# A change to a kernel

A Trainium2 kernel in raw Bass. Each change is traced through the code before it is run; then its result is given, and at the end why.

## The inputs

From the reference program:

~~~python
kernel_name = 'mk_cond_resid_d2_seqx_r2_4dc504'
~~~

The reference program's inputs, by name, type and shape:

~~~text
x: float32 [8, 1024, 512]
itok_B_0_8: int32 [8]
condB_tauraws: float32 [8]
cond_256: float32 [8, 128]
condB_bn2: float32 [8]
cond_1024: float32 [8, 512]
L0_cond_W1: float32 [10, 512, 128]
L0_cond_b1: float32 [10, 128]
L0_cond_W2: float32 [10, 128, 512]
L0_cond_b2: float32 [10, 512]
L0_cond_gamma: float32 [10, 512]
L0_cond_beta: float32 [10, 512]
L1_cond_tau_ctx: float32 []
L1_cond_Wg: float32 [512, 1024]
L1_cond_bg: float32 [512]
L1_cond_Wn1: float32 [128, 512]
L1_cond_bn1: float32 [128]
L1_cond_Wsoma: float32 [512, 512]
L1_cond_bsoma: float32 [512]
L1_cond_Wtemp: float32 [512, 512]
L1_cond_btemp: float32 [512]
L1_cond_Wout: float32 [512, 512]
L1_cond_gamma: float32 [512]
L1_cond_beta: float32 [512]
~~~

## The kernel

This version passes the check below. Parts that the changes do not touch are left out, as marked.

~~~python
import concourse.bass as bass
from concourse import mybir
from contextlib import ExitStack
P = 128
BATCHES, SEQ, C = 8, 1024, 512
A = 128
D = 8
LANGS = 10
TOK = 512
TILES = BATCHES * SEQ // TOK
NB = TOK // P
NC = C // P
L = 32
NI = P // L
NQ = 4
NH = D // NQ
SPANS = TOK // L
LEVELS = 10
EPS = 1e-5
HC = C // 2
PIECES = NB * NH * 2
AT_DBITS = 0
AT_DMASK = AT_DBITS + 5 * L
AT_QBITS = AT_DMASK + L
AT_QMASK = AT_QBITS + 5 * 32
AT_TBITS = AT_QMASK + 32
AT_RBITS = AT_TBITS + 5 * L
AT_IMASK = AT_RBITS + 5
BITS = AT_IMASK + NI
AL_JD, AL_Q, AL_ROW, AL_CTX = 0, 1, 3, 11
ALS = 12
def cond_resid_kernel(nc, x, xc, ids, w1, w2, b1, b2, g0, be0, wg, wn1, wsoma, wtemp, wout, wn2,
                      bg, g1, be1, cols, taus, bn2, blend, eye, bits, out):
    F = mybir.dt.float32
    R = mybir.dt.float32r
    ALU = mybir.AluOpType
    ACT = mybir.ActivationFunctionType
    AX = mybir.AxisListType
    out_tiles = out.rearrange("b (h t) c -> (b h) t c", t=TOK)
    ctx = ExitStack()
    with ctx:
        def sb(name, shape, dt=F):
            return ctx.enter_context(nc.sbuf_tensor(name, shape, dt))
        def bank(name):
            return ctx.enter_context(nc.psum_tensor(name, [P, 512], F))
        def sem(name):
            return ctx.enter_context(nc.semaphore(name))
        Wg = [sb(f"Wg_{p}", [P, 2 * NC, C], R) for p in ("hi", "lo")]
        Wn1 = [sb(f"Wn1_{p}", [P, NC, A], R) for p in ("hi", "lo")]
        Wsoma = [sb(f"Wsoma_{p}", [P, NC, C], R) for p in ("hi", "lo")]
        Wtemp = [sb(f"Wtemp_{p}", [P, NC, C], R) for p in ("hi", "lo")]
        Wout = sb("Wout", [P, NC, C])
        Wn2 = sb("Wn2", [P, D])
        bg_row = sb("bg_row", [P, C])
        gamma1_row = sb("gamma1_row", [P, C])
        beta1_row = sb("beta1_row", [P, C])
        bn2_row = sb("bn2_row", [P, D])
        col = sb("col", [P, 9])
        lang = sb("lang", [1, BATCHES], mybir.dt.int32)
# ... lines 60 to 65 left out
        ident = sb("ident", [P, P])
# ... lines 67 to 73 left out
        x_t = grep[0]
        xT = grep[1]
        x1_back = grep[1]
        hid = sb("hid", [P, TOK])
        x1 = [sb(f"x1_{n}", [P, NB, C]) for n in range(2)]
# ... lines 79 to 83 left out
        U = sb("U", [P, 4, NI, HC])
# ... lines 85 to 88 left out
        V = [sb(f"V_{n}", [P, C]) for n in range(2)]
        T_sb = [hid, sb("T_sb", [P, C])]
        soma = sb("soma", [P, NC, TOK])
# ... lines 92 to 97 left out
        g_dram = nc.dram_tensor("g_spans", [2, P, C], F, kind="Internal").ap()
        x1_dram = nc.dram_tensor("x1_tiles", [2, P, NB * C], F, kind="Internal").ap()
        stage = [soma[:, :, :], res, T_sb[1][:, :].rearrange("p (n m) -> p n m", n=NC)]
        spare = Arep[:, :, :, :].rearrange("p b h t -> p (b h t)")
        con = spare[:, 0:BITS]
# ... lines 103 to 105 left out
        blend_c = V[1][:, 0:NC * D].rearrange("p (n d) -> p n d", d=D)
# ... lines 107 to 110 left out
        Tp = [bank(f"Tp{n}") for n in range(2)]
        smp = bank("smp")
        ld_split = [sem(f"ld_split{n}") for n in range(5)]
        ld_w = sem("ld_w")
        ld_small = sem("ld_small")
        ld_ids = sem("ld_ids")
        ld_x = sem("ld_x")
        ld_xT = sem("ld_xT")
        ld_back = sem("ld_back")
        ld_lang = sem("ld_lang")
        x1_stored = sem("x1_stored")
# ... lines 122 to 126 left out
        full = {n: sem(f"{n}_full") for n in names}
        blend_spread = sem("blend_spread")
        split_hi = sem("split_hi")
        h_ready, gate_ready, h1_ready, soma_ready = sem("h_ready"), sem("gate_ready"), sem("h1_ready"), sem("soma_ready")
        msig_ready, sig_ready, x1hi_ready = sem("msig_ready"), sem("sig_ready"), sem("x1hi_ready")
        T_ready, thi_ready, out_copied, emahi_ready = sem("T_ready"), sem("thi_ready"), sem("out_copied"), sem("emahi_ready")
        setup_exp = sem("setup_exp")
        split_lo = sem("split_lo")
        setup_step = sem("setup_step")
        blend_ready = sem("blend_ready")
        tables_ready = sem("tables_ready")
        sg_ready, ln1_step, res_ready = sem("sg_ready"), sem("ln1_step"), sem("res_ready")
        y_ready, ln0_step, x1_ready = sem("y_ready"), sem("ln0_step"), sem("x1_ready")
        m_pre, m_ready, Bm_ready, mrep_ready, A_ready = sem("m_pre"), sem("m_ready"), sem("Bm_ready"), sem("mrep_ready"), sem("A_ready")
        pre_ready, g_ready, U_ready, V_ready = sem("pre_ready"), sem("g_ready"), sem("U_ready"), sem("V_ready")
# ... lines 142 to 146 left out
        def upto(per_tile, tile, j):
            return tile * per_tile + (j + 1)
        def run_slots(eng, slot, first=-1):
            pairs = (TILES - 2) // 2
            for k in range(first, 1):
                slot(k, k & 1, False, k >= 0, True, (k - 1) // 2)
            if first < 1:
                with eng.Fori(0, pairs) as r:
                    slot(r * 2 + 1, 1, True, True, True, r)
                    slot(r * 2 + 2, 0, True, True, True, r)
            for k in range(2 * pairs + 1, TILES + 1):
                slot(k, k & 1, True, k < TILES, k + 1 < TILES, (k - 1) // 2)
# ... lines 159 to 164 left out
        def bank_of(order, banks, name, j):
            at = [n for n, (s, _, i) in enumerate(order) if (s, i) == (name, j)][0]
            return banks[at % len(banks)]
        def wait_bank(pe, order, banks, k, name, j):
            at = [n for n, (s, _, i) in enumerate(order) if (s, i) == (name, j)][0]
            while True:
# ... lines 171 to 176 left out
                if isinstance(k, int):
                    if k < -1:
                        return
                    if not 0 <= tile < TILES:
                        continue
                pe.wait_ge(read_by[s], upto(names[s], tile, i))
                return
        block = ctx.enter_context(nc.Block())
        @block.sync
        def _(sp):
            sp.dma_start(lang[:, :], ids).then_inc(ld_ids, 16)
            sp.wait_ge(ld_ids, 16)
            def load_language(batch):
                one = sp.value_load(lang[0:1, bass.ds(batch, 1)], min_val=0, max_val=LANGS - 1)
                sp.dma_start(W1[:, :, :], w1[bass.ds(one, 1)].rearrange("a (n p) m -> p (a n) m", p=P)).then_inc(ld_lang, 16)
                sp.dma_start(W2[:, :], w2[bass.ds(one, 1)].rearrange("a p m -> p (a m)")).then_inc(ld_lang, 16)
                sp.dma_start(b1_col[:, :], b1[bass.ds(one, 1)].rearrange("a (p m) -> p (a m)", p=P)).then_inc(ld_lang, 16)
                for row, src in ((b2_row, b2), (gamma0_row, g0), (beta0_row, be0)):
                    sp.dma_start(row[:, :], src[bass.ds(one, 1)].to_broadcast([P, C])).then_inc(ld_lang, 16)
            def load_split(n, src, dst):
                sp.dma_start(dst, src.rearrange("(n p) m -> p n m", p=P)).then_inc(ld_split[n], 16)
            def first_loads():
                sp.dma_start(alpha[:, 0, :], taus).then_inc(ld_small, 16)
                sp.dma_start(col[:, :], cols).then_inc(ld_small, 16)
                sp.dma_start(bn2_row[:, :], bn2.to_broadcast([P, D])).then_inc(ld_small, 16)
                sp.dma_start(blend_c, blend).then_inc(ld_small, 16)
                sp.dma_start(ident[:, :], eye).then_inc(ld_small, 16)
                sp.dma_start(con, bits).then_inc(ld_small, 16)
                load_split(0, wn1, stage[2])
                load_split(1, wsoma, stage[0])
                load_split(2, wg[0:C], stage[1])
                sp.dma_start(Wn2[:, :], wn2).then_inc(ld_w, 16)
                for row, src in ((bg_row, bg), (gamma1_row, g1), (beta1_row, be1)):
                    sp.dma_start(row[:, :], src.to_broadcast([P, C])).then_inc(ld_w, 16)
                sp.wait_ge(split_lo, 2)
                load_split(3, wg[C:2 * C], stage[0])
                sp.wait_ge(split_lo, 3)
                load_split(4, wtemp, stage[1])
                sp.dma_start(Wout[:, :, :], wout.rearrange("(n p) m -> p n m", p=P)).then_inc(ld_w, 16)
            def slot(k, odd, has_prev, has_cur, has_next, r):
                if has_next:
                    if odd:
                        load_language(r + 1)
                    if has_cur and has_prev:
                        sp.wait_ge(U_ready, upto(PIECES, k - 1, 3 * PIECES // 4 - 1))
                    elif has_cur:
                        sp.wait_ge(x1_ready, upto(4, k, NB - 1))
                    sp.dma_start(x_t[:, :, :], x[bass.ds(k + 1, 1)].rearrange("a (n p) c -> p (a n) c", p=P)).then_inc(ld_x, 16)
                    if has_cur and has_prev:
                        sp.wait_ge(U_ready, upto(PIECES, k - 1, PIECES - 1))
                    sp.dma_start(xT[:, :, :], xc[bass.ds(k + 1, 1)].rearrange("a (n p) t -> p (a n) t", p=P)).then_inc(ld_xT, 16)
                if not has_cur and not has_prev:
                    first_loads()
                if has_prev:
                    if has_next:
                        sp.wait_ge(full["h"], upto(1, k + 1, 0))
                    else:
                        sp.wait_ge(U_ready, upto(PIECES, k - 1, PIECES - 1))
                    sp.dma_start(x1_back[:, :, :].rearrange("p b c -> p (b c)"), x1_dram[odd ^ 1]).then_inc(ld_back, 16)
                def store_result():
                    for b in range(NB):
                        sp.wait_ge(res_ready, upto(4, k - 1, b))
                        sp.dma_start(out_tiles[bass.ds(k - 1, 1), b * P:(b + 1) * P, :].rearrange("a p c -> p (a c)"),
                                     res[:, b, :]).then_inc(stored, 16)
                if has_next and not has_cur:
                    sp.wait_ge(x1_ready, upto(4, k + 1, NB - 1))
                if has_prev and not has_cur:
                    store_result()
                if has_cur:
                    for b in range(NB):
                        if b == 1 and has_prev:
                            store_result()
                        sp.wait_ge(g_ready, upto(4, k, b))
                        sp.dma_start(g_dram[b % 2], g[:, b % 2, :]).then_inc(g_stored, 16)
                        sp.wait_ge(g_stored, 16 * upto(4, k, b))
                        for q in range(NQ):
                            sp.dma_start(grep[b % 2][q * L:(q + 1) * L, :, :],
                                         g_dram[b % 2].rearrange("(i s) c -> s i c", s=L)).then_inc(grep_in[b % 2], 16)
                if has_next:
                    if has_cur:
                        sp.wait_ge(x1_stored, 16 * upto(1, k, 0))
                    sp.dma_start(x1_dram[odd ^ 1], x1[odd ^ 1][:, :, :].rearrange("p b c -> p (b c)")).then_inc(x1_stored, 16)
            run_slots(sp, slot)
            sp.wait_ge(stored, 16 * NB * TILES)
            sp.wait_ge(x1_stored, 16 * TILES)
        @block.gpsimd
        def _(pool):
            nc.gpsimd.memset(minus_half, -0.5).then_inc(half_ready, 1)
            pool.wait_ge(half_ready, 1)
            def slot(k, odd, has_prev, has_cur, has_next, r):
                if has_cur:
                    for n in range(NC):
                        if n == 0:
                            if has_prev:
                                pool.wait_ge(full["Uused"], upto(PIECES // 2, k - 1, PIECES // 2 - 1))
                            pool.wait_ge(x1lo_ready, upto(4, k, NB - 1))
                        if n == 0 and not has_prev:
                            pool.wait_ge(blend_spread, 1)
                        nc.gpsimd.tensor_tensor(ema[:, n, :], x1T[0][:, n, :].bitcast(F), x1T[1][:, n, :].bitcast(F),
                                                ALU.add).then_inc(whole_ready, 1)
                if has_next:
                    pool.wait_ge(ld_x, 16 * upto(1, k + 1, 0))
                    if odd:
                        pool.wait_ge(ld_lang, 96 * (r + 2))
                    for b in range(NB):
                        if has_prev:
                            pool.wait_ge(g_ready, upto(4, k - 1, b))
                            if b == 0:
                                pool.wait_ge(x1_stored, 16 * upto(1, k - 1, 0))
                        nc.gpsimd.tensor_tensor(x1[odd ^ 1][:, b, :], x_t[:, b, :], b2_row[:, :], ALU.add).then_inc(xb2_ready, 1)
                        pool.wait_ge(xb2_ready, upto(4, k + 1, b))
                        nc.gpsimd.tensor_tensor(x_t[:, b, :], x_t[:, b, :], beta0_row[:, :], ALU.add).then_inc(xbeta_ready, 1)
                if has_prev:
                    pool.wait_ge(ld_back, 16 * upto(1, k - 1, 0))
                    if isinstance(k, int):
                        pool.wait_ge(ld_w, 16 * 5)
                    for b in range(NB):
                        nc.gpsimd.tensor_tensor(x1_back[:, b, :], x1_back[:, b, :], beta1_row[:, :], ALU.add).then_inc(x1b_ready, 1)
                    pool.wait_ge(ln1_step, upto(13, k - 1, 8))
                    nc.gpsimd.tensor_tensor(rstd1, rstd1, minus_half, ALU.pow).then_inc(rstd1_ready, 1)
                if has_next:
                    pool.wait_ge(ln0_step, upto(13, k + 1, 8))
                    nc.gpsimd.tensor_tensor(rstd0, rstd0, minus_half, ALU.pow).then_inc(rstd0_ready, 1)
            slot(-1, 1, False, False, True, -1)
            pool.wait_ge(ld_w, 16 * 5)
            run_slots(pool, slot, first=0)
        @block.scalar
        def _(act):
            def split(n, stage_n, dst):
                act.wait_ge(ld_split[n], 16)
                nc.scalar.activation(dst, stage[stage_n], ACT.Identity).then_inc(split_hi, 1)
            def slot(k, odd, has_prev, has_cur, has_next, r):
                def high(name, b, dst, ready):
                    act.wait_ge(full[name], upto(4, k, b))
                    nc.scalar.activation(dst[0][:, :, b * P:(b + 1) * P],
                                         bank_of(chan_order, chan, name, b)[:, :].rearrange("p (n t) -> p n t", n=NC),
                                         ACT.Identity).then_inc(ready, 1)
                def soma_gelu(e):
                    act.wait_ge(full["soma"], upto(4, k, e))
                    nc.scalar.activation(soma[:, e, :], bank_of(chan_order, chan, "soma", e)[:, :], ACT.Gelu,
                                         bias=col[:, 1 + e:2 + e]).then_inc(soma_ready, 1)
# ... lines 318 to 331 left out
                if has_cur:
                    for n in range(NC):
                        act.wait_ge(ema_ready, upto(4, k, n))
                        nc.scalar.activation(seq[0][:, n, :], ema[:, n, :], ACT.Identity).then_inc(emahi_ready, 1)
                if has_prev:
                    for b in range(NB):
                        act.wait_ge(full["out"], upto(4, k - 1, b))
                        nc.scalar.activation(res[:, b, :], bank_of(tok_order, tokp, "out", b)[:, :],
                                             ACT.Identity).then_inc(out_copied, 1)
                if has_cur:
                    act.wait_ge(full["n1"], upto(1, k, 0))
                    nc.scalar.activation(hid[:, :], bank_of(chan_order, chan, "n1", 0)[:, :], ACT.Gelu,
                                         bias=col[:, 0:1]).then_inc(h1_ready, 1)
                    soma_gelu(0)
                    act.wait_ge(m_pre, upto(1, k, 0))
                    nc.scalar.activation(m_nat, m_nat, ACT.Sigmoid).then_inc(msig_ready, 1)
                def open_gate(b):
                    act.wait_ge(pre_ready, upto(4, k, b))
                    nc.scalar.activation(g[:, b % 2, :], g[:, b % 2, :], ACT.Sigmoid).then_inc(sig_ready, 1)
                def trace(b):
                    act.wait_ge(full["T"], upto(4, k, b))
                    nc.scalar.activation(T_sb[b % 2][:, :], Tp[b % 2][:, :], ACT.Identity).then_inc(T_ready, 1)
                if has_cur:
                    for b in range(3):
                        open_gate(b)
                    trace(0)
                    open_gate(3)
                    trace(1)
                    soma_gelu(1)
# ... lines 361 to 367 left out
                    high("tt", 3, seq, thi_ready)
            act.wait_ge(ld_small, 96)
            nc.scalar.activation(alpha[:, 0, :], alpha[:, 0, :], ACT.Exp).then_inc(setup_exp, 1)
            act.wait_ge(blend_ready, 1)
            nc.scalar.activation(blend_c, blend_c, ACT.Exp).then_inc(setup_exp, 1)
            split(0, 2, Wn1[0][:, :, :])
            slot(-1, 1, False, False, True, -1)
            split(1, 0, Wsoma[0][:, :, :])
            split(2, 1, Wg[0][:, 0:NC, :])
            act.wait_ge(blend_spread, 1)
            for hh in range(NH):
                nc.scalar.activation(w_qs[:, hh, :], Tp[hh][:, :], ACT.Identity)
            nc.scalar.activation(w_jd[:, :], smp[:, :], ACT.Identity).then_inc(setup_exp, 1)
            split(3, 0, Wg[0][:, NC:2 * NC, :])
            split(4, 1, Wtemp[0][:, :, :])
            run_slots(act, slot, first=0)
        @block.vector
        def _(dve):
            steps = [0]
            def link(ins):
                steps[0] += 1
                ins.then_inc(setup_step, 1)
                dve.wait_ge(setup_step, steps[0])
            V_ = nc.vector
            def split(n, stage_n, dst):
                dve.wait_ge(split_hi, n + 1)
                V_.tensor_tensor(dst[1], stage[stage_n], dst[0].bitcast(F), ALU.subtract).then_inc(split_lo, 1)
            def power(dst, at, level, column):
                for n in range(5):
                    bit = con[:, at + 32 * n:at + 32 * (n + 1)]
                    a = alpha_1[:, level + n, column:column + 1]
                    link(V_.tensor_scalar(dst if n == 0 else factor, bit, a, 1.0, ALU.mult, ALU.add))
                    if n:
                        link(V_.tensor_tensor(dst, dst, factor, ALU.mult))
            def small_tables():
                dve.wait_ge(ld_small, 96)
                link(V_.tensor_reduce(blend_s, blend_c, AX.X, ALU.max))
                V_.tensor_tensor(blend_c, blend_c, blend_s.unsqueeze(2).to_broadcast([P, NC, D]), ALU.subtract).then_inc(blend_ready, 1)
                dve.wait_ge(setup_exp, 1)
                link(V_.tensor_scalar(alpha[:, 0, :], alpha[:, 0, :], 1.0, None, ALU.add))
                link(V_.reciprocal(alpha[:, 0, :], alpha[:, 0, :]))
                V_.tensor_copy(alpha_ctx[:, :], alpha[:, 0, AL_CTX:AL_CTX + 1])
                dve.wait_ge(setup_exp, 2)
                link(V_.tensor_reduce(blend_s, blend_c, AX.X, ALU.add))
                link(V_.reciprocal(blend_s, blend_s))
                link(V_.tensor_tensor(blend_c, blend_c, blend_s.unsqueeze(2).to_broadcast([P, NC, D]), ALU.mult))
                for hh in range(NH):
                    for n in range(NC):
                        V_.tensor_copy(blend_x[:, hh, n, :].rearrange("p (q s) -> p q s", q=NQ),
                                       blend_c[:, n, hh * NQ:(hh + 1) * NQ].unsqueeze(2).to_broadcast([P, NQ, L]))
                for n in range(NC):
                    last = V_.tensor_copy(blend_x[:, 2, n, :].rearrange("p (j d) -> p j d", d=D),
                                          blend_c[:, n, :].unsqueeze(1).to_broadcast([P, SPANS, D]))
                last.then_inc(blend_ready, 1)
            def decay_tables():
                for n in range(1, LEVELS):
                    link(V_.tensor_tensor(alpha[:, n, :], alpha[:, n - 1, :], alpha[:, n - 1, :], ALU.mult))
                link(V_.tensor_scalar(alpha_1, alpha, 1.0, None, ALU.subtract))
                for hh in range(NH):
                    power(Dpow[:, hh, :], AT_DBITS, 0, AL_Q + hh)
                    link(V_.tensor_tensor(Dpow[:, hh, :], Dpow[:, hh, :], con[:, AT_DMASK:AT_DMASK + L], ALU.mult))
                power(Qpow, AT_QBITS, 5, AL_JD)
                link(V_.tensor_tensor(Qpow, Qpow, con[:, AT_QMASK:AT_QMASK + 32], ALU.mult))
                power(Tpow, AT_TBITS, 0, AL_JD)
                link(V_.tensor_scalar(Tpow, Tpow, alpha[:, 0, AL_JD:AL_JD + 1], None, ALU.mult))
                V_.tensor_tensor(Epow[:, :, :].rearrange("p x (i t) -> p (x i) t", t=L), Qpow.unsqueeze(2).to_broadcast([P, 32, L]),
                                 Tpow.unsqueeze(1).to_broadcast([P, 32, L]), ALU.mult)
                power_s = factor[:, D:2 * D]
                for n in range(5):
                    bit = con[:, AT_RBITS + n:AT_RBITS + n + 1]
                    link(V_.tensor_scalar(factor[:, 0:D] if n else power_s, alpha_1[:, n, AL_ROW:AL_ROW + D], bit, 1.0, ALU.mult, ALU.add))
                    if n:
                        link(V_.tensor_tensor(power_s, power_s, factor[:, 0:D], ALU.mult))
                V_.tensor_tensor(Rpow[:, :, :], power_s.unsqueeze(1).to_broadcast([P, NI, D]),
                                 con[:, AT_IMASK:AT_IMASK + NI].unsqueeze(2).to_broadcast([P, NI, D]),
                                 ALU.mult).then_inc(tables_ready, 1)
                dve.wait_ge(tables_ready, 1)
            def slot(k, odd, has_prev, has_cur, has_next, r):
                new = x1[odd ^ 1]
                def low(name, b, dst, hi_ready, ready):
                    dve.wait_ge(hi_ready, upto(4, k, b))
                    at = slice(b * P, (b + 1) * P)
                    V_.tensor_tensor(dst[1][:, :, at], bank_of(chan_order, chan, name, b)[:, :].rearrange("p (n t) -> p n t", n=NC),
                                     dst[0][:, :, at].bitcast(F), ALU.subtract).then_inc(ready, 1)
                def context(n):
                    if odd and n == 0:
                        dve.wait_ge(last_kept, upto(1, k - 1, 0))
                    dve.wait_ge(whole_ready, upto(4, k, n))
                    V_.tensor_tensor_scan(ema[:, n, :], alpha_ctx[:, 0:1].to_broadcast([P, TOK]), ema[:, n, :],
                                          ema_last[:, n:n + 1] if odd else 0.0, ALU.mult, ALU.add).then_inc(ema_ready, 1)
# ... lines 458 to 476 left out
                def input_statistics(b):
                    dve.wait_ge(y_ready, upto(4, k + 1, b))
                    V_.bn_stats(stats0[odd][:, b, :], new[:, b, :]).then_inc(ln0_step, 1)
                for b in range(NB):
# ... lines 481 to 483 left out
                    if has_next:
                        dve.wait_ge(full["y"], upto(4, k + 1, b))
                        dve.wait_ge(xb2_ready, upto(4, k + 1, b))
                        V_.tensor_tensor(new[:, b, :], bank_of(tok_order, tokp, "y", b)[:, :], new[:, b, :],
# ... lines 488 to 491 left out
                            input_statistics(b - 1)
                if has_next:
                    input_statistics(NB - 1)
                if has_prev:
                    for b in range(NB):
                        if isinstance(k, int):
                            dve.wait_ge(ln1_step, upto(13, k - 1, b))
# ... lines 499 to 517 left out
                def result():
                    dve.wait_ge(rstd1_ready, upto(1, k - 1, 0))
                    for b in range(NB):
                        dve.wait_ge(ln1_step, upto(13, k - 1, 9 + b))
                        dve.wait_ge(x1b_ready, upto(4, k - 1, b))
                        V_.scalar_tensor_tensor(res[:, b, :], res[:, b, :], rstd1[:, b:b + 1], x1_back[:, b, :],
                                                ALU.mult, ALU.add).then_inc(res_ready, 1)
# ... lines 525 to 533 left out
                def input_normed():
                    dve.wait_ge(rstd0_ready, upto(1, k + 1, 0))
                    for b in range(NB):
                        dve.wait_ge(ln0_step, upto(13, k + 1, 9 + b))
                        dve.wait_ge(xbeta_ready, upto(4, k + 1, b))
                        V_.scalar_tensor_tensor(new[:, b, :], new[:, b, :], rstd0[:, b:b + 1], x_t[:, b, :],
                                                ALU.mult, ALU.add).then_inc(x1_ready, 1)
                if has_next:
                    input_normed()
                if has_cur:
# ... lines 544 to 559 left out
                    def gate_logits(b):
                        dve.wait_ge(full["wg"], upto(4, k, b))
                        if b == 2:
                            dve.wait_ge(full["S"], upto(2, k, 0))
                        V_.tensor_tensor(g[:, b % 2, :], bank_of(tok_order, tokp, "wg", b)[:, :], bg_row[:, :],
                                         ALU.add).then_inc(pre_ready, 1)
                    def gated(b):
                        dve.wait_ge(sig_ready, upto(4, k, b))
                        V_.tensor_tensor(g[:, b % 2, :], g[:, b % 2, :], x1[odd][:, b, :], ALU.mult).then_inc(g_ready, 1)
                    def span_states(half):
                        rows = slice(half * 64, half * 64 + 64)
                        dve.wait_ge(full["S"], upto(2, k, half))
                        V_.tensor_tensor(V[odd][rows, :], smp[rows, :], w_jd[rows, :], ALU.mult).then_inc(V_ready, 1)
                    gate_logits(0)
                    dve.wait_ge(full["mrep"], upto(1, k, 0))
                    V_.tensor_copy(m_rep.rearrange("p (b i) h -> p b i h", b=NB),
                                   smp[:, 32:32 + NI * NB * NH].rearrange("p (i b h) -> p b i h", i=NI, b=NB)).then_inc(mrep_ready, 1)
                    gated(0)
                    if has_prev:
                        result()
                    dve.wait_ge(mrep_ready, upto(1, k, 0))
                    V_.tensor_tensor(Arep[:, :, :, :],
                                     m_rep.unsqueeze(3).to_broadcast([P, NB * NI, NH, L]),
                                     Dpow[:, :, :].unsqueeze(1).to_broadcast([P, NB * NI, NH, L]),
# ... lines 584 to 602 left out
                    low("tt", 2, seq, thi_ready, tlo_ready)
                    low("tt", 3, seq, thi_ready, tlo_ready)
            small_tables()
            split(0, 2, [w[:, :, :] for w in Wn1])
            slot(-1, 1, False, False, True, -1)
            split(1, 0, [w[:, :, :] for w in Wsoma])
            split(2, 1, [w[:, 0:NC, :] for w in Wg])
            split(3, 0, [w[:, NC:2 * NC, :] for w in Wg])
            split(4, 1, [w[:, :, :] for w in Wtemp])
            decay_tables()
            run_slots(dve, slot, first=0)
        @block.tensor
        def _(pe):
            def product(dst, lhsT, rhs, steps, signal):
                for n in range(steps):
                    last = nc.tensor.matmul(dst, lhsT(n), rhs(n), start=(n == 0), stop=(n == steps - 1))
                last.then_inc(full[signal], 1)
            def split_product(dst, lhsT, rhs, steps, first=True, final=True):
                for n in range(steps):
                    for m, (a, b) in enumerate(((0, 0), (0, 1), (1, 0))):
                        last = nc.tensor.matmul(dst, lhsT(a, n), rhs(b, n), start=(first and n == 0 and m == 0),
                                                stop=(final and n == steps - 1 and m == 2))
                return last
            def slot(k, odd, has_prev, has_cur, has_next, r):
                def chan_bank(name, j):
                    wait_bank(pe, chan_order, chan, k, name, j)
                    return bank_of(chan_order, chan, name, j)
                def tok_bank(name, j):
                    wait_bank(pe, tok_order, tokp, k, name, j)
                    return bank_of(tok_order, tokp, name, j)
                def x1_by_channels(b):
                    ps = chan_bank("trx", b)
                    pe.wait_ge(x1_ready, upto(4, k, b))
                    for n in range(NC):
                        last = nc.tensor.transpose(ps[:, n * P:(n + 1) * P], x1[odd][:, b, n * P:(n + 1) * P], ident[:, :])
                    last.then_inc(full["trx"], 1)
                def temporal_gate(e):
                    ps = chan_bank("temp", e)
                    if e == 0:
                        pe.wait_ge(tlo_ready, upto(4, k - 1, NB - 1))
                        if isinstance(k, int):
                            pe.wait_ge(split_lo, 5)
                    at = slice(e * P, (e + 1) * P)
                    split_product(ps[:, :], lambda a, n: Wtemp[a][:, n, at], lambda a, n: seq[a][:, n, :],
                                  NC).then_inc(full["temp"], 1)
                def soma_of(e):
                    ps = chan_bank("soma", e)
                    at = slice(e * P, (e + 1) * P)
                    split_product(ps[:, :], lambda a, n: Wsoma[a][:, n, at], lambda a, n: x1T[a][:, n, :],
                                  NC).then_inc(full["soma"], 1)
# ... lines 653 to 660 left out
                if has_next:
                    pe.wait_ge(ld_xT, 16 * upto(1, k + 1, 0))
                    if odd:
                        pe.wait_ge(ld_lang, 96 * (r + 2))
                    ps = chan_bank("h", 0)
                    product(ps[:, :], lambda n: W1[:, n, :], lambda n: xT[:, n, :], NC, "h")
                for b in range(NB):
                    if has_prev:
                        if b == 0:
                            pe.wait_ge(sg_ready, upto(4, k - 1, NC - 1))
                            if isinstance(k, int):
                                pe.wait_ge(ld_w, 16 * 5)
                        ps = tok_bank("out", b)
                        product(ps[:, :], lambda n: soma[:, n, b * P:(b + 1) * P], lambda n: Wout[:, n, :], NC, "out")
                    if has_next:
# ... lines 676 to 679 left out
                if has_cur:
                    ps = chan_bank("n1", 0)
                    pe.wait_ge(x1lo_ready, upto(4, k, NB - 1))
                    split_product(ps[:, :], lambda a, n: Wn1[a][:, n, :], lambda a, n: x1T[a][:, n, :], NC).then_inc(full["n1"], 1)
                    if isinstance(k, int):
                        pe.wait_ge(split_lo, 4)
                    soma_of(0)
                    pe.wait_ge(h1_ready, upto(1, k, 0))
                    if has_prev:
                        pe.wait_ge(V_ready, upto(2, k - 1, 1))
                    else:
                        pe.wait_ge(setup_exp, 3)
                    for b in range(NB):
                        last = nc.tensor.matmul(smp[:, b * D:(b + 1) * D], hid[:, b * P:(b + 1) * P], Wn2[:, :],
                                                start=True, stop=True)
                    last.then_inc(full["m"], 1)
                    pe.wait_ge(emalo_ready, upto(4, k, NC - 1))
                def value_gate(b, part):
                    ps = tok_bank("wg", b) if part == 0 else bank_of(tok_order, tokp, "wg", b)
                    src, at = (x1T, seq)[part], slice(b * P, (b + 1) * P)
                    last = split_product(ps[:, :], lambda a, n: src[a][:, n, at], lambda a, n: Wg[a][:, part * NC + n, :],
                                         NC, first=part == 0, final=part == 1)
                    if part:
                        last.then_inc(full["wg"], 1)
                def spread_modulation():
                    pe.wait_ge(m_ready, upto(1, k, 0))
                    for i in range(NI):
                        for q in range(NQ):
                            last = nc.tensor.matmul(smp[q * L:(q + 1) * L, 32 + 8 * i:40 + 8 * i], ident[:, i * L:(i + 1) * L],
                                                    U[:, 3, NI - 1, q:NB * D:NQ], start=True, stop=True)
                    last.then_inc(full["mrep"], 1)
                def span_states(half):
                    pe.wait_ge(g_ready, upto(4, k, 2 * half + 1))
                    if half == 0:
                        pe.wait_ge(Bm_ready, upto(1, k, 0))
                        pe.wait_ge(mrep_ready, upto(1, k, 0))
                    for b in (2 * half, 2 * half + 1):
                        last = nc.tensor.matmul(smp[b * 32:(b + 1) * 32, :], Bm[:, b, :, :].rearrange("p i d -> p (i d)"),
                                                g[:, b % 2, :], start=True, stop=True)
                    last.then_inc(full["S"], 1)
                def within_spans(b, hh):
                    if b == 0 and hh == 0:
                        pe.wait_ge(A_ready, upto(1, k, 0))
                    if hh == 0:
                        if b >= 2 or has_prev:
                            pe.wait_ge(T_ready, upto(4, k, b - 2))
                        elif b == 0:
                            pe.wait_ge(setup_exp, 3)
                    for c in range(2):
                        n = 4 * b + 2 * hh + c
                        pe.wait_ge(U_ready, upto(PIECES, k, n))
                        at = slice(c * HC, (c + 1) * HC)
                        for i in range(NI):
                            last = nc.tensor.matmul(Tp[b % 2][i * L:(i + 1) * L, at], Arep[:, b * NI + i, hh, :],
                                                    U[:, (n + 2) % 4, i, :], start=(hh == 0 and c == 0), stop=False)
                    last.then_inc(full["Uused"], 1)
                def from_before(b):
                    pe.wait_ge(V_ready, upto(2, k, b // 2))
                    rows = slice(0, 64 * (b // 2 + 1))
                    if odd:
                        nc.tensor.matmul(Tp[b % 2][:, :], Epow[:, NB + b, :], V[0][:, :], start=False, stop=False)
                    nc.tensor.matmul(Tp[b % 2][:, :], Epow[rows, b, :], V[odd][rows, :],
                                     start=False, stop=True).then_inc(full["T"], 1)
                def trace_by_channels(b):
                    ps = chan_bank("tt", b)
                    pe.wait_ge(T_ready, upto(4, k, b))
                    for n in range(NC):
                        last = nc.tensor.transpose(ps[:, n * P:(n + 1) * P], T_sb[b % 2][:, n * P:(n + 1) * P], ident[:, :])
                    last.then_inc(full["tt"], 1)
                if has_cur:
                    value_gate(0, 0)
# ... lines 751 to 777 left out
                    soma_of(3)
                    trace_by_channels(3)
            pe.wait_ge(ld_small, 96)
            slot(-1, 1, False, False, True, -1)
            pe.wait_ge(blend_ready, 2)
            for n in range(NC):
                at = slice(n * P, (n + 1) * P)
                for hh in range(NH):
                    nc.tensor.transpose(Tp[hh][:, at], blend_x[:, hh, n, :], ident[:, :])
                last = nc.tensor.transpose(smp[:, at], blend_x[:, 2, n, :], ident[:, :])
            last.then_inc(blend_spread, 1)
            pe.wait_ge(tables_ready, 1)
            run_slots(pe, slot, first=0)
def shape_constants():
    import numpy as np
    r = np.arange(P)
    con = np.zeros((P, BITS), np.float32)
    t = np.arange(32)
    def bits(at, n):
        n = np.clip(n, 0, 31)
        for k in range(5):
            con[:, at + 32 * k:at + 32 * (k + 1)] = (n >> k) & 1
    d = t[None, :] - (r % L)[:, None]
    bits(AT_DBITS, d)
    con[:, AT_DMASK:AT_DMASK + L] = d >= 0
    n = t[None, :] - (r // D)[:, None] - 1
    bits(AT_QBITS, n)
    con[:, AT_QMASK:AT_QMASK + 32] = n >= 0
    bits(AT_TBITS, np.broadcast_to(t[None, :], (P, 32)))
    for k in range(5):
        con[:, AT_RBITS + k] = ((L - 1 - r % L) >> k) & 1
    con[:, AT_IMASK:AT_IMASK + NI] = (r // L)[:, None] == np.arange(NI)[None, :]
    return con
def kernel(x, itok_B_0_8, condB_tauraws, cond_256, condB_bn2, cond_1024, L0_cond_W1, L0_cond_b1, L0_cond_W2,
# ... lines 812 to 840 left out
    args = {n: nc.dram_tensor(f"in_{n}", a.shape, mybir.dt.from_np(a.dtype), kind="ExternalInput").ap()
            for n, a in arrays.items()}
    out = nc.dram_tensor("out", (BATCHES, SEQ, C), mybir.dt.float32, kind="ExternalOutput").ap()
# ... lines 844 to 847 left out
~~~

## The check

Each version is built for the chip and then run in the instruction-level simulator with its race detector on. The run must end, and the outputs must be finite and agree with the reference within bounds. A version can fail by a data race, a semaphore race, a deadlock, NaN or inf, wrong values, a read of memory that it has not written, or a refusal by the build. The simulator fills memory that was never written with NaN and refuses most reads of bytes that still belong to an earlier tile. The race detector takes semaphore waits and drains, with what follows from them, as order. Queue order serves between TensorE's matmuls and transposes, except in the row-tile case below; on another engine it does not order a compute instruction's write after an earlier compute instruction's read, whatever the distance. It also counts as data races, when nothing orders them, two engines on one PSUM bank and 32-partition quadrant, reads included; two matmuls from different row tiles of one tiling mode into one bank and quadrant; and two Pool instructions in which different Q7 cores both read or both write the same 16 partitions, the cores being counted from each operand's start partition. A wait on an engine's compute instruction covers its earlier compute instructions. Most reads of SBUF or PSUM bytes last written under another tensor's name are refused, padding included.

## Change 1, to the kernel above

~~~diff
--- before.py
+++ after.py
@@ -111,7 +111,7 @@
         Tp = [bank(f"Tp{n}") for n in range(2)]
         smp = bank("smp")
         ld_split = [sem(f"ld_split{n}") for n in range(5)]
-        ld_w = sem("ld_w")
+        ld_rows, ld_wout = sem("ld_rows"), sem("ld_wout")
         ld_small = sem("ld_small")
         ld_ids = sem("ld_ids")
         ld_x = sem("ld_x")
@@ -184,8 +184,6 @@
         block = ctx.enter_context(nc.Block())
         @block.sync
         def _(sp):
-            sp.dma_start(lang[:, :], ids).then_inc(ld_ids, 16)
-            sp.wait_ge(ld_ids, 16)
             def load_language(batch):
                 one = sp.value_load(lang[0:1, bass.ds(batch, 1)], min_val=0, max_val=LANGS - 1)
                 sp.dma_start(W1[:, :, :], w1[bass.ds(one, 1)].rearrange("a (n p) m -> p (a n) m", p=P)).then_inc(ld_lang, 16)
@@ -195,38 +193,49 @@
                     sp.dma_start(row[:, :], src[bass.ds(one, 1)].to_broadcast([P, C])).then_inc(ld_lang, 16)
             def load_split(n, src, dst):
                 sp.dma_start(dst, src.rearrange("(n p) m -> p n m", p=P)).then_inc(ld_split[n], 16)
+            def load_x(tile):
+                sp.dma_start(x_t[:, :, :], x[bass.ds(tile, 1)].rearrange("a (n p) c -> p (a n) c", p=P)).then_inc(ld_x, 16)
+            def load_xT(tile):
+                sp.dma_start(xT[:, :, :], xc[bass.ds(tile, 1)].rearrange("a (n p) t -> p (a n) t", p=P)).then_inc(ld_xT, 16)
             def first_loads():
+                sp.dma_start(lang[:, :], ids).then_inc(ld_ids, 16)
                 sp.dma_start(alpha[:, 0, :], taus).then_inc(ld_small, 16)
+                sp.dma_start(blend_c, blend).then_inc(ld_small, 16)
+                sp.dma_start(con, bits).then_inc(ld_small, 16)
+                sp.dma_start(ident[:, :], eye).then_inc(ld_small, 16)
                 sp.dma_start(col[:, :], cols).then_inc(ld_small, 16)
                 sp.dma_start(bn2_row[:, :], bn2.to_broadcast([P, D])).then_inc(ld_small, 16)
-                sp.dma_start(blend_c, blend).then_inc(ld_small, 16)
-                sp.dma_start(ident[:, :], eye).then_inc(ld_small, 16)
-                sp.dma_start(con, bits).then_inc(ld_small, 16)
+                load_xT(0)
+                sp.wait_ge(ld_ids, 16)
+                load_language(0)
+                load_x(0)
                 load_split(0, wn1, stage[2])
                 load_split(1, wsoma, stage[0])
                 load_split(2, wg[0:C], stage[1])
-                sp.dma_start(Wn2[:, :], wn2).then_inc(ld_w, 16)
-                for row, src in ((bg_row, bg), (gamma1_row, g1), (beta1_row, be1)):
-                    sp.dma_start(row[:, :], src.to_broadcast([P, C])).then_inc(ld_w, 16)
+            def second_loads():
+                sp.wait_ge(full["h"], 1)
+                load_xT(1)
+                sp.wait_ge(x1_ready, NB)
+                load_x(1)
                 sp.wait_ge(split_lo, 2)
                 load_split(3, wg[C:2 * C], stage[0])
+                sp.dma_start(Wn2[:, :], wn2).then_inc(ld_rows, 16)
+                for row, src in ((bg_row, bg), (gamma1_row, g1), (beta1_row, be1)):
+                    sp.dma_start(row[:, :], src.to_broadcast([P, C])).then_inc(ld_rows, 16)
                 sp.wait_ge(split_lo, 3)
                 load_split(4, wtemp, stage[1])
-                sp.dma_start(Wout[:, :, :], wout.rearrange("(n p) m -> p n m", p=P)).then_inc(ld_w, 16)
+                sp.dma_start(Wout[:, :, :], wout.rearrange("(n p) m -> p n m", p=P)).then_inc(ld_wout, 16)
+                sp.dma_start(x1_dram[0], x1[0][:, :, :].rearrange("p b c -> p (b c)")).then_inc(x1_stored, 16)
             def slot(k, odd, has_prev, has_cur, has_next, r):
-                if has_next:
+                if not has_prev:
+                    second_loads()
+                elif has_next:
                     if odd:
                         load_language(r + 1)
-                    if has_cur and has_prev:
-                        sp.wait_ge(U_ready, upto(PIECES, k - 1, 3 * PIECES // 4 - 1))
-                    elif has_cur:
-                        sp.wait_ge(x1_ready, upto(4, k, NB - 1))
-                    sp.dma_start(x_t[:, :, :], x[bass.ds(k + 1, 1)].rearrange("a (n p) c -> p (a n) c", p=P)).then_inc(ld_x, 16)
-                    if has_cur and has_prev:
-                        sp.wait_ge(U_ready, upto(PIECES, k - 1, PIECES - 1))
-                    sp.dma_start(xT[:, :, :], xc[bass.ds(k + 1, 1)].rearrange("a (n p) t -> p (a n) t", p=P)).then_inc(ld_xT, 16)
-                if not has_cur and not has_prev:
-                    first_loads()
+                    sp.wait_ge(U_ready, upto(PIECES, k - 1, 3 * PIECES // 4 - 1))
+                    load_x(k + 1)
+                    sp.wait_ge(U_ready, upto(PIECES, k - 1, PIECES - 1))
+                    load_xT(k + 1)
                 if has_prev:
                     if has_next:
                         sp.wait_ge(full["h"], upto(1, k + 1, 0))
@@ -238,9 +247,7 @@
                         sp.wait_ge(res_ready, upto(4, k - 1, b))
                         sp.dma_start(out_tiles[bass.ds(k - 1, 1), b * P:(b + 1) * P, :].rearrange("a p c -> p (a c)"),
                                      res[:, b, :]).then_inc(stored, 16)
-                if has_next and not has_cur:
-                    sp.wait_ge(x1_ready, upto(4, k + 1, NB - 1))
-                if has_prev and not has_cur:
+                if not has_cur:
                     store_result()
                 if has_cur:
                     for b in range(NB):
@@ -253,10 +260,10 @@
                             sp.dma_start(grep[b % 2][q * L:(q + 1) * L, :, :],
                                          g_dram[b % 2].rearrange("(i s) c -> s i c", s=L)).then_inc(grep_in[b % 2], 16)
                 if has_next:
-                    if has_cur:
-                        sp.wait_ge(x1_stored, 16 * upto(1, k, 0))
+                    sp.wait_ge(x1_stored, 16 * upto(1, k, 0))
                     sp.dma_start(x1_dram[odd ^ 1], x1[odd ^ 1][:, :, :].rearrange("p b c -> p (b c)")).then_inc(x1_stored, 16)
-            run_slots(sp, slot)
+            first_loads()
+            run_slots(sp, slot, first=0)
             sp.wait_ge(stored, 16 * NB * TILES)
             sp.wait_ge(x1_stored, 16 * TILES)
         @block.gpsimd
@@ -289,7 +296,7 @@
                 if has_prev:
                     pool.wait_ge(ld_back, 16 * upto(1, k - 1, 0))
                     if isinstance(k, int):
-                        pool.wait_ge(ld_w, 16 * 5)
+                        pool.wait_ge(ld_rows, 16 * 4)
                     for b in range(NB):
                         nc.gpsimd.tensor_tensor(x1_back[:, b, :], x1_back[:, b, :], beta1_row[:, :], ALU.add).then_inc(x1b_ready, 1)
                     pool.wait_ge(ln1_step, upto(13, k - 1, 8))
@@ -297,9 +304,7 @@
                 if has_next:
                     pool.wait_ge(ln0_step, upto(13, k + 1, 8))
                     nc.gpsimd.tensor_tensor(rstd0, rstd0, minus_half, ALU.pow).then_inc(rstd0_ready, 1)
-            slot(-1, 1, False, False, True, -1)
-            pool.wait_ge(ld_w, 16 * 5)
-            run_slots(pool, slot, first=0)
+            run_slots(pool, slot)
         @block.scalar
         def _(act):
             def split(n, stage_n, dst):
@@ -339,9 +344,13 @@
                         nc.scalar.activation(res[:, b, :], bank_of(tok_order, tokp, "out", b)[:, :],
                                              ACT.Identity).then_inc(out_copied, 1)
                 if has_cur:
+                    if not has_prev:
+                        split(3, 0, Wg[0][:, NC:2 * NC, :])
                     act.wait_ge(full["n1"], upto(1, k, 0))
                     nc.scalar.activation(hid[:, :], bank_of(chan_order, chan, "n1", 0)[:, :], ACT.Gelu,
                                          bias=col[:, 0:1]).then_inc(h1_ready, 1)
+                    if not has_prev:
+                        act.wait_ge(split_lo, 4)
                     soma_gelu(0)
                     act.wait_ge(m_pre, upto(1, k, 0))
                     nc.scalar.activation(m_nat, m_nat, ACT.Sigmoid).then_inc(msig_ready, 1)
@@ -354,6 +363,8 @@
                 if has_cur:
                     for b in range(3):
                         open_gate(b)
+                        if b == 0 and not has_prev:
+                            split(4, 1, Wtemp[0][:, :, :])
                     trace(0)
                     open_gate(3)
                     trace(1)
@@ -370,16 +381,14 @@
             nc.scalar.activation(alpha[:, 0, :], alpha[:, 0, :], ACT.Exp).then_inc(setup_exp, 1)
             act.wait_ge(blend_ready, 1)
             nc.scalar.activation(blend_c, blend_c, ACT.Exp).then_inc(setup_exp, 1)
-            split(0, 2, Wn1[0][:, :, :])
-            slot(-1, 1, False, False, True, -1)
-            split(1, 0, Wsoma[0][:, :, :])
-            split(2, 1, Wg[0][:, 0:NC, :])
             act.wait_ge(blend_spread, 1)
             for hh in range(NH):
                 nc.scalar.activation(w_qs[:, hh, :], Tp[hh][:, :], ACT.Identity)
             nc.scalar.activation(w_jd[:, :], smp[:, :], ACT.Identity).then_inc(setup_exp, 1)
-            split(3, 0, Wg[0][:, NC:2 * NC, :])
-            split(4, 1, Wtemp[0][:, :, :])
+            slot(-1, 1, False, False, True, -1)
+            split(0, 2, Wn1[0][:, :, :])
+            split(1, 0, Wsoma[0][:, :, :])
+            split(2, 1, Wg[0][:, 0:NC, :])
             run_slots(act, slot, first=0)
         @block.vector
         def _(dve):
@@ -492,6 +501,8 @@
                             input_statistics(b - 1)
                 if has_next:
                     input_statistics(NB - 1)
+                if has_cur and not has_prev:
+                    split(3, 0, [w[:, NC:2 * NC, :] for w in Wg])
                 if has_prev:
                     for b in range(NB):
                         if isinstance(k, int):
@@ -570,6 +581,8 @@
                         rows = slice(half * 64, half * 64 + 64)
                         dve.wait_ge(full["S"], upto(2, k, half))
                         V_.tensor_tensor(V[odd][rows, :], smp[rows, :], w_jd[rows, :], ALU.mult).then_inc(V_ready, 1)
+                    if not has_prev:
+                        dve.wait_ge(ld_rows, 16 * 4)
                     gate_logits(0)
                     dve.wait_ge(full["mrep"], upto(1, k, 0))
                     V_.tensor_copy(m_rep.rearrange("p (b i) h -> p b i h", b=NB),
@@ -577,6 +590,9 @@
                     gated(0)
                     if has_prev:
                         result()
+                    else:
+                        split(4, 1, [w[:, :, :] for w in Wtemp])
+                        dve.wait_ge(setup_exp, 3)
                     dve.wait_ge(mrep_ready, upto(1, k, 0))
                     V_.tensor_tensor(Arep[:, :, :, :],
                                      m_rep.unsqueeze(3).to_broadcast([P, NB * NI, NH, L]),
@@ -603,13 +619,11 @@
                     low("tt", 2, seq, thi_ready, tlo_ready)
                     low("tt", 3, seq, thi_ready, tlo_ready)
             small_tables()
+            decay_tables()
+            slot(-1, 1, False, False, True, -1)
             split(0, 2, [w[:, :, :] for w in Wn1])
-            slot(-1, 1, False, False, True, -1)
             split(1, 0, [w[:, :, :] for w in Wsoma])
             split(2, 1, [w[:, 0:NC, :] for w in Wg])
-            split(3, 0, [w[:, NC:2 * NC, :] for w in Wg])
-            split(4, 1, [w[:, :, :] for w in Wtemp])
-            decay_tables()
             run_slots(dve, slot, first=0)
         @block.tensor
         def _(pe):
@@ -669,7 +683,7 @@
                         if b == 0:
                             pe.wait_ge(sg_ready, upto(4, k - 1, NC - 1))
                             if isinstance(k, int):
-                                pe.wait_ge(ld_w, 16 * 5)
+                                pe.wait_ge(ld_wout, 16)
                         ps = tok_bank("out", b)
                         product(ps[:, :], lambda n: soma[:, n, b * P:(b + 1) * P], lambda n: Wout[:, n, :], NC, "out")
                     if has_next:
@@ -680,19 +694,22 @@
                 if has_cur:
                     ps = chan_bank("n1", 0)
                     pe.wait_ge(x1lo_ready, upto(4, k, NB - 1))
+                    if not has_prev:
+                        pe.wait_ge(split_lo, 2)
                     split_product(ps[:, :], lambda a, n: Wn1[a][:, n, :], lambda a, n: x1T[a][:, n, :], NC).then_inc(full["n1"], 1)
-                    if isinstance(k, int):
-                        pe.wait_ge(split_lo, 4)
                     soma_of(0)
                     pe.wait_ge(h1_ready, upto(1, k, 0))
                     if has_prev:
                         pe.wait_ge(V_ready, upto(2, k - 1, 1))
                     else:
                         pe.wait_ge(setup_exp, 3)
+                        pe.wait_ge(ld_rows, 16 * 4)
                     for b in range(NB):
                         last = nc.tensor.matmul(smp[:, b * D:(b + 1) * D], hid[:, b * P:(b + 1) * P], Wn2[:, :],
                                                 start=True, stop=True)
                     last.then_inc(full["m"], 1)
+                    if not has_prev:
+                        pe.wait_ge(split_lo, 4)
                     pe.wait_ge(emalo_ready, upto(4, k, NC - 1))
                 def value_gate(b, part):
                     ps = tok_bank("wg", b) if part == 0 else bank_of(tok_order, tokp, "wg", b)
@@ -734,6 +751,8 @@
                                                     U[:, (n + 2) % 4, i, :], start=(hh == 0 and c == 0), stop=False)
                     last.then_inc(full["Uused"], 1)
                 def from_before(b):
+                    if b == 0 and not has_prev:
+                        pe.wait_ge(tables_ready, 1)
                     pe.wait_ge(V_ready, upto(2, k, b // 2))
                     rows = slice(0, 64 * (b // 2 + 1))
                     if odd:
@@ -778,7 +797,6 @@
                     soma_of(3)
                     trace_by_channels(3)
             pe.wait_ge(ld_small, 96)
-            slot(-1, 1, False, False, True, -1)
             pe.wait_ge(blend_ready, 2)
             for n in range(NC):
                 at = slice(n * P, (n + 1) * P)
@@ -786,8 +804,7 @@
                     nc.tensor.transpose(Tp[hh][:, at], blend_x[:, hh, n, :], ident[:, :])
                 last = nc.tensor.transpose(smp[:, at], blend_x[:, 2, n, :], ident[:, :])
             last.then_inc(blend_spread, 1)
-            pe.wait_ge(tables_ready, 1)
-            run_slots(pe, slot, first=0)
+            run_slots(pe, slot)
 def shape_constants():
     import numpy as np
     r = np.arange(P)
~~~

### Trace

1. Diff, hunk by hunk.
- Semaphores: `ld_w` becomes `ld_rows` (Wn2, bg_row, gamma1_row, beta1_row: 4 × 16 = 64) and `ld_wout` (Wout: 16).
- SP: `first_loads` now brings ids, tables, xT(0), language 0, x(0) and splits 0-2. `second_loads` runs in slot 0: xT(1), x(1), splits 3-4, the rows, Wout, the store of x1[0]. `run_slots(sp, slot, first=0)`.
- Pool: the inner wait becomes `ld_rows` 64; the standalone `pool.wait_ge(ld_w, 16 * 5)` goes.
- ACT: splits 3 and 4 move into slot 0, with `split_lo` 4 before `soma_gelu(0)`; w_qs and w_jd are copied before slot -1.
- DVE: `decay_tables` moves before slot -1; splits 3 and 4 move into slot 0; waits on `ld_rows` and `setup_exp` 3 are added.
- PE: blend transposes come first; waits on `split_lo` 4 and `tables_ready` move, waits on `split_lo` 2 and `ld_rows` are added, and the `ld_w` wait before "out" becomes `ld_wout` 16.

2. Slot numbering. TOK = 512 gives TILES = 16 and pairs = 7. With first=0, slot 0 is traced as an int with has_prev False. Slots 1..14 come from `eng.Fori(0, pairs) as r`, where k is `r * 2 + 1` or `r * 2 + 2`, an expression over a loop register. Slots 15 and 16 are ints again. With first=-1, slot -1 gets r = (-2)//2 = -1, the value passed explicitly before, so the Pool and PE calls are equivalent.

3. SP ring buffers. Could `load_xT(1)` overwrite xT while tile 0's product reads it? `sp.wait_ge(full["h"], 1)` follows the last "h" matmul, so that closes. Could `load_x(1)` overwrite x_t early? `sp.wait_ge(x1_ready, NB)` means four `input_normed` results, each after its own `xbeta_ready` wait, so both engines are done. The language load for tile 0 waits on `ld_ids`; odd slot 1 then calls `load_language(1)`. Counts 96, 192 match `96 * (r + 2)`.

4. x1 stores. `second_loads` stores x1[0] to x1_dram[0] after `x1_ready` 4. The end of slot 0 waits `x1_stored` 16 and stores x1[1]. Pool in slot 1 overwrites x1[0] only after `x1_stored` 16. The read-back in slot 1 of x1_dram[0] follows SP's own wait. Counts agree.

5. Staging. soma holds Wsoma, then the second Wg half: load 3 waits `split_lo` 2, which follows the low pass of split 1 and, through `split_hi`, the high pass. ACT writes soma in `soma_gelu(0)` only after `split_lo` 4. res takes split 4's load after `split_lo` 3. Its next printed writer is the "out" copy in slot 1, after `full["out"]`, hence after `sg_ready` from DVE code later than split 4. T_sb[1] is next written by `trace(1)`, after the slot 0 chain.

6. Does the new order deadlock? ACT gives `setup_exp` 2, DVE gives `blend_ready` 2, PE gives `blend_spread`, ACT gives `setup_exp` 3; no arrow points back. In slot 0, split 3's load needs only `split_lo` 2, which comes before slot 0 on DVE. Split 4's high pass comes after `open_gate(0)`, and DVE's low pass after `gated(0)`, which needs only `sig_ready` 1. SP issues load 4 before its first `g_ready` wait. No cycle appears in the printed lines; slot lines on ACT, DVE and PE are partly left out.

7. Tables. con lies in Arep, and `decay_tables` ends with `dve.wait_ge(tables_ready, 1)`, ahead of the Arep write. Epow's PE reader waits `tables_ready` 1 in `from_before(0)`. w_jd's reader follows `setup_exp` 3. The aliases on the omitted allocation lines cannot be judged.

8. The rows. bg_row is read after DVE's `ld_rows` 64, and Wn2 after PE's. Is beta1_row in Pool's slot 1 covered? There k is symbolic, so `if isinstance(k, int): pool.wait_ge(ld_rows, 16 * 4)` is not emitted. But Pool first waits `g_ready` of tile 0 in its has_next part, and DVE's `gated(0)` comes after DVE's `ld_rows` wait. That closes beta1_row by transitivity. gamma1_row's printed lines are omitted, but DVE itself already waited.

9. Wout. The only writer is `sp.dma_start(Wout[:, :, :], ...).then_inc(ld_wout, 16)`. The only reader is PE's "out" product, under has_prev, first in slot 1. The only wait is

`if isinstance(k, int): pe.wait_ge(ld_wout, 16)`

In slot 1 k is `r * 2 + 1` with a loop register, so no wait is emitted. The slots that do emit it are 15 and 16. Slot 0 is an int, but has_prev is False there.

10. Can another path order it? Before the change, Pool's `ld_w` 80 wait stood before its slot 0, so `xb2_ready`, then `y_ready`, carried Wout's landing to PE. That wait is deleted. The replacement waits on DVE and PE name `ld_rows`, which Wout does not increment. `ld_wout` is a new name, so unchanged omitted lines cannot wait on it.

11. Does SP's later traffic help? Wout's DMA is issued just before the x1[0] store, and `x1_stored` 16 is waited for by SP and Pool. The Trainium skill's DMA page states that completion is not FIFO per issuing engine and that a later DMA's semaphore says nothing of an earlier DMA's other engines. So that wait covers x1_dram, not Wout. `ld_split[4]` was issued before Wout and covers less. Nothing orders the write of Wout and the matmul read in slots 1 to 14.

12. Would it show as values? 1 MiB issued early in slot 0 has probably landed long before slot 1's "out", so the data would likely be right and finite. The fault is the missing order, which the detector counts whatever the timing.

13. Weighing: every other moved access closes, with the staging buffers the busiest. The Wout read in slot 1 is unordered on every schedule. The forecast is a data race between the Wout load and PE's first "out" matmul. The remaining doubt is whether the detector credits the later store on the same queue.

Verdict before the run: it fails with a data race (chance of passing: 14 in 100).

### Result

The version passed the check.

## Why change 1 passed

A near version failed with a data race:

~~~text
RaceCondition: Single-core race (core 0)
WRITE(soma) without proper synchronization with prior op READ(soma) which is DVE instruction #127, but this WRITE is only synchronized with DVE instructions through #122.
Prior Instruction I-1247 : DVE TensorTensor wait:S[split_hi]>=4 out=[dt.float32r@Wg_lo_set+2048:[[4096, 128], [1, 2048]]] in=[dt.float32@soma_set:[[2048, 128], [1, 2048]], dt.float32@Wg_hi_set+2048:[[4096, 128], [1, 2048]]] op=AluOpType.subtract  update:S[split_lo]++1
[cut]
~~~

From that version to this one:

~~~diff
--- before.py
+++ after.py
@@ -350,4 +350,6 @@
                     nc.scalar.activation(hid[:, :], bank_of(chan_order, chan, "n1", 0)[:, :], ACT.Gelu,
                                          bias=col[:, 0:1]).then_inc(h1_ready, 1)
+                    if not has_prev:
+                        act.wait_ge(split_lo, 4)
                     soma_gelu(0)
                     act.wait_ge(m_pre, upto(1, k, 0))
~~~

The easiest break was the buffer `soma`, staging for `split(3, 0, ...)` and then output of `soma_gelu(0)`. The earlier kernel had PE wait `split_lo` 4 before `soma_of(0)`, so ACT's wait on `full["soma"]` implied that DVE's split 3 had ended. The change moves PE's wait below the "m" matmuls, leaving only `split_lo` 2 before `soma_of(0)`.

`act.wait_ge(split_lo, 4)` before `soma_gelu(0)` restores the order directly. The near version lacks it, and its message says the write of soma is synchronized with DVE only through #122 while I-1247, instruction #127, reads `soma_set`. Its `split_hi` 4 wait and `Wg_lo` output identify split 3. The message does not print the writer; it is likely `soma_gelu(0)`. The rule, that a write needs a wait covering the earlier read on another engine, comes from the message.

For Wout, likely cover: SP issues it before slot 0's g stores, waits `g_stored`, then issues the `grep` loads; PE waits `U_ready` in `within_spans`. The check says a wait on an engine's compute instruction covers its earlier compute instructions; its crediting of DMAs so is inferred from the pass. DVE's wait on `grep_in` is not printed.

On a chip. No chip run of this version is shown, and a pass in the simulator leaves that open.

The trace in hindsight. Step 11 went wrong. It asked only what `x1_stored` and `ld_split[4]` cover and read "completion is not FIFO per issuing engine" as "no later DMA covers an earlier one". The Trainium skill's DMA page gives a later k = 1 DMA as its counterexample. It also says the increment lands after every earlier write from that SDMA engine. Wout and the g store both span 128 partitions, so by its rule k is 16 for both, and `sp.wait_ge(g_stored, 16 * upto(4, k, b))` in slot 0 can cover Wout. The x1[0] store, issued after Wout, spans 128 partitions too, so step 11's "covers x1_dram, not Wout" fails by the same rule.

Step 9's missing explicit wait is read correctly from the print, but step 11's "Nothing orders" did not follow: the printed `pe.wait_ge(U_ready, upto(PIECES, k, n))` was never tried. Step 13's "on every schedule" was therefore unsupported.

Step 5 named the right ACT wait without noting that PE's earlier one had moved. The trace also skipped Wtemp's `split_lo` 5 wait, under the same int test; split 4 precedes the Arep write on DVE, likely carried to PE by `A_ready`.

To carry over. When a change moves or drops a load's explicit wait, follow later DMAs of the same queue, with their k, through every semaphore chain to the reader before calling it unordered. When a wait moves on one engine, check which other engine relied on it for reuse of a staging buffer.
